# A change to a kernel

A Trainium2 kernel in raw Bass. Each change is traced through the code before it is run; then its result is given, and at the end why.

## The inputs

From the reference program:

~~~python
kernel_name = 'mk_seq_preln_d1_jaxref_r4_8b9ab8'
~~~

The reference program's inputs, by name, type and shape:

~~~text
L0_attn_x: float32 [2, 1024, 512]
L0_attn_Wq: float32 [512, 64]
L0_attn_Wk: float32 [512, 64]
L0_attn_Wv: float32 [512, 128]
L0_attn_Wo: float32 [128, 512]
L0_attn_Wb: float32 [512, 64]
L0_attn_bb: float32 [64]
L0_attn_Wd: float32 [512, 64]
L0_attn_bd: float32 [64]
L0_ffn_w1: float32 [1408, 512]
L0_ffn_w2: float32 [1408, 512]
L0_ffn_w3: float32 [512, 1408]
~~~

## The kernel

This version passes the check below. Parts that the changes do not touch are left out, as marked.

~~~python
import concourse.bass as bass
from concourse import mybir
from contextlib import ExitStack
class Steps:
    def __init__(self):
        self.n = 0
    def next(self):
        self.n += 1
        return self.n
def build_gated_delta_ternary_ffn(nc, x, Wq, Wk, Wv, Wo, Wb, bb, Wd, bd, w1, w2, w3, out):
    f32, f16, u32 = mybir.dt.float32, mybir.dt.float16, mybir.dt.uint32
    ALU, ACT, AX = mybir.AluOpType, mybir.ActivationFunctionType, mybir.AxisListType
    B, T, D = x.shape
    K, V, H = Wq.shape[1], Wv.shape[1], w1.shape[0]
    P = 128
    C = T // P
    DT, HT = D // P, H // P
    G = C // 2
    NL = 7
    FRONT = C - 2
    LN_EPS, Q_EPS = 1e-5, 1e-8
    WN = HT * D
    QU = 4
    SL = WN // QU
    XS = 2048.0
    HS = 64.0
    QS = 3
# ... lines 28 to 33 left out
    with ctx:
        def sb(name, shape, dt=f32):
            return ctx.enter_context(nc.sbuf_tensor(name, shape, dt))
        def pb(name, dt=f32, n=512):
            return ctx.enter_context(nc.psum_tensor(name, [P, n], dt))
        def sem(name):
            return ctx.enter_context(nc.semaphore(name))
        x_sb = sb("x_sb", [P, B, C, D])
        XT = DT * 512
        w_nat = sb("w_nat", [P, 3 * WN + XT])
        nat = [w_nat[:, at:at + WN] for at in (0, WN + XT, 2 * WN + XT)]
# ... lines 45 to 49 left out
        bias = sb("bias", [P, 2])
        store = sb("store", [P, C, 6 * P])
        X = sb("X", [P, NL, 2 * P])
        tot = sb("tot", [P, 2, P])
        tmk = sb("tmk", [P, 2, 2 * 2 * P])
        xn = sb("xn", [P, B, D])
        xn2 = sb("xn2", [P, B, D])
        xs = sb("xs", [P, B, 2, D], f16)
        xnT = sb("xnT", [P, 2, DT, B, P])
        stats, stats2 = sb("stats", [P, B, 6]), sb("stats2", [P, B, 6])
        mv, mv2 = sb("mv", [P, B, 2]), sb("mv2", [P, B, 2])
        ve, rs0, rs1 = sb("ve", [P, B]), sb("rs0", [P, B]), sb("rs1", [P, B])
        rs, rs2 = sb("rs", [P, B]), sb("rs2", [P, B])
        rconst = sb("rconst", [P, 6, B])
        idle = sb("idle", [P, 4 * C])
        ident = sb("ident", [P, P])
        ones = sb("ones", [P, P])
        mask = sb("mask", [P, NL, P // 2])
        sc = sb("sc", [P, B, P])
        abs_part = sb("abs_part", [P, 3, QU])
        abs_sum = sb("abs_sum", [P, 3])
        thr = sb("thr", [P, 2, 3])
        under = sb("under", [P, 3, D], f16)
        q12, q3 = sb("q12", [P, QS, 2, D], f16), sb("q3", [P, QS, D], f16)
        GT = sb("GT", [P, P])
        S = sb("S", [P, V])
        oT = sb("oT", [P, B, P])
# ... lines 77 to 102 left out
        consts = sem("consts")
        resid_ready = sem("resid_ready")
        pool_steps, dve_steps, act_steps = sem("pool_steps"), sem("dve_steps"), sem("act_steps")
        stats_ready, rstd_ready, xn_ready = sem("stats_ready"), sem("rstd_ready"), sem("xn_ready")
        tile_T = sem("tile_T")
        xnT0_ready, xnT1_ready = sem("xnT0_ready"), sem("xnT1_ready")
        proj_done, v_done, v_stored = sem("proj_done"), sem("v_done"), sem("v_stored")
# ... lines 110 to 118 left out
        scores_ready, gt_ready, o_done = sem("scores_ready"), sem("gt_ready"), sem("o_done")
        state_ready, oT_ready, attn_done = sem("state_ready"), sem("oT_ready"), sem("attn_done")
        stats2_ready, rstd2_ready, xn2_ready = sem("stats2_ready"), sem("rstd2_ready"), sem("xn2_ready")
        xhi_ready, xlo_ready, xT_in = sem("xhi_ready"), sem("xlo_ready"), sem("xT_in")
        gate_done, up_done = sem("gate_done"), sem("up_done")
        sig_ready, hid_ready, hi_ready, lo_ready = (sem("sig_ready"), sem("hid_ready"), sem("hi_ready"),
                                                    sem("lo_ready"))
        down_done, y_ready, y_stored = sem("down_done"), sem("y_ready"), sem("y_stored")
        def kept(c, a, b):
            return store[:, c, a * P:b * P]
# ... lines 129 to 132 left out
        def F(c, l):
            return FG(c, l)[:, 0:P]
        def Gk(c, l):
            return FG(c, l)[:, P:2 * P]
        def half(b):
            return slice(b * K, (b + 1) * K)
        def second(ap, l):
            return ap.rearrange("p (n two h) -> p n two h", two=2, h=2 ** l)[:, :, 1, :]
        def level(ap, l):
            return ap.rearrange("p (n h) -> p n h", h=2 ** l)
# ... lines 143 to 151 left out
        def scratch(c):
            return scratch_front if c < FRONT else scratch_tail[c - FRONT]
        def turned(c):
            return (xnT if c < FRONT else xnT_tail)[:, c % 2, :, :, :]
        def t_bank(c, b):
            return bank[b] if c < FRONT else pd
        def z_bank(c):
            return bank[2] if c < FRONT else pd
        def wo_bank(c, b):
            return bank[b] if c < 2 else pab[b]
        UNITS = HT + DT
        PE_AFTER = {"levels": (2, 8), "o": (4, 10), "wo": (5, 11)}
        DVE_AFTER = {"chain0": (0, 6), "chain1": (1, 7), "masks": (2, 8), "state": (4, 10),
                     "norm2": (5, 11), "apply": (6, 12), "xlo": (7, 13)}
        ACT_AFTER = {"gt": (2, 8), "oT": (4, 10), "xhi": (7, 13)}
        TAIL_G = 1
        PE_TAIL = {"turn0": (5, 9), "turn1": (6, 10), "z": (7, 11), "v": (8, 12)}
        ACT_TAIL = {"turned0": (6, 10), "zcopy": (8, 12), "exps": (11, 12)}
        DVE_TAIL = {"mean_var": (2, 5), "norm": (3, 8), "turned1": (7, 11), "gates": (12, 13),
                    "vcopy": (8, 12)}
        W12_AT = {u: (u + 4,) for u in range(HT - 4)}
        W3_AT = {3: (0,), 4: (1,), 5: (2,), 6: (3,), 7: (4, 5), 8: (6, 7), 9: (8, 9), 10: (10,)}
        def stages(after, u):
            return [(s, k) for s in after for k in range(2) if after[s][k] == u]
        def tile(c, b):
            return x_sb[:, b, c, :]
        def xT_tile(c, b):
            at = 2 * (c % 2) + b
            return xT[:, c // 2, :, :, at * P:(at + 1) * P].rearrange("p s t n -> p (s t) n")
        def tiles(ap):
            return ap.rearrange("p (t n) -> p t n", t=DT)
        carried = Steps()
        def carry_wait():
            n = carried.next()
            nc.vector.memset(idle[:, n - 1:n], 0.0)
        block = ctx.enter_context(nc.Block())
        @block.sync
        def _(sp_):
            def load_x(c):
                for b in range(B):
                    sp_.dma_start(x_sb[:, b, c, :], x_v[:, b, c, :]).then_inc(x_in[c], 16)
# ... lines 193 to 220 left out
            load_w(2, 1)
            sp_.dma_start(wo[:, :], Wo).then_inc(wo_in, 16)
            load_x(6)
            load_x(7)
            def turn_x(c):
                for b in range(B):
                    sp_.wait_ge(xlo_ready, B * c + b + 1)
                    sp_.dma_start_transpose(xT_tile(c, b), xs[:, b, :, :].rearrange("p s n -> p (s n)")
                                            ).then_inc(xT_in, 16)
            def turn_w12(j):
                sp_.wait_ge(quantised12, j + 1)
                sp_.dma_start_transpose(w12T[:, :, j * P:(j + 1) * P],
                                        q12[:, j % QS, :, :].rearrange("p a n -> p (a n)")
                                        ).then_inc(w12_in[j % QS], 16)
            def turn_w3(j):
                sp_.wait_ge(quantised3, j + 1)
                sp_.dma_start_transpose(w3T[:, j, :].rearrange("p (t n) -> p t n", t=DT), q3[:, j % QS, :]
                                        ).then_inc(w3_in[j % QS], 16)
            def store_y(g, m):
                sp_.wait_ge(y_ready, 4 * g + m + 1)
                sp_.dma_start(out_v[:, m % 2, 2 * g + m // 2, :],
                              x_sb[:, m % 2, 2 * g + m // 2, :]).then_inc(y_stored, 16)
            turn_x(0)
            turn_w12(0)
            turn_x(1)
            for j in range(1, 4):
                turn_w12(j)
            for g in range(G):
                for u in range(UNITS):
                    if g == 0:
# ... lines 251 to 258 left out
                    if u >= HT:
                        store_y(g, u - HT)
            sp_.wait_ge(y_stored, 16 * 4 * G)
        @block.gpsimd
        def _(pool):
            st = Steps()
            def link(ins):
                ins.then_inc(pool_steps, 1)
                pool.wait_ge(pool_steps, st.next())
            nc.gpsimd.memset(ones[:, :], 1.0)
            for n, value in enumerate((LN_EPS, -0.5, -0.5, 1.5, -0.5 * XS, 1.5 * XS)):
                nc.gpsimd.memset(rconst[:, n, :], value)
            nc.gpsimd.memset(tmk[:, :, :], 1.0)
            nc.gpsimd.memset(sc[:, :, :], 0.0)
            nc.gpsimd.memset(S[:, :], 0.0)
            link(nc.gpsimd.memset(ident[:, :], 0.0))
            nc.gpsimd.affine_select(out=ident[:, :], in_=ident[:, :], compare_op=ALU.not_equal,
                                    fill=1.0, base=0, pattern=[[-1, P]], channel_multiplier=1
                                    ).then_inc(consts, 1)
            def make_masks(levels):
                for l in levels:
                    h, n = 2 ** l, P // 2 ** (l + 1)
                    m = level(mask[:, l, :], l)
                    link(nc.gpsimd.affine_select(out=m, in_=level(ones[:, 0:P // 2], l),
                                                     compare_op=ALU.is_ge, fill=0.0, base=0,
                                                     pattern=[[-2 * h, n], [0, h]], channel_multiplier=1))
                    nc.gpsimd.affine_select(out=m, in_=m, compare_op=ALU.is_gt, fill=0.0, base=h,
                                            pattern=[[2 * h, n], [0, h]], channel_multiplier=-1)
            def rstd(mv, rs, scale, out_sem):
                k = 2 if scale == 1.0 else 4
                def op(out, a, b, alu):
                    return nc.gpsimd.tensor_tensor(out[:, :], a, b, alu)
                link(op(ve, mv[:, :, 1], rconst[:, 0, :], ALU.add))
                link(op(rs0, ve[:, :], rconst[:, 1, :], ALU.pow))
                link(op(rs1, rs0[:, :], rs0[:, :], ALU.mult))
                link(op(rs1, rs1[:, :], ve[:, :], ALU.mult))
                link(op(rs1, rs1[:, :], rconst[:, k, :], ALU.mult))
                link(op(rs1, rs1[:, :], rconst[:, k + 1, :], ALU.add))
                op(rs, rs1[:, :], rs0[:, :], ALU.mult).then_inc(out_sem, 1)
            def norm(c):
                pool.wait_ge(stats_ready, c + 1)
                if c > 0:
                    pool.wait_ge(xn_ready, c)
                rstd(mv, rs, 1.0, rstd_ready)
            def gates(c):
                s = scratch(c)
                pool.wait_ge(z_ready, c + 1)
                pool.wait_ge(u_ready, c + 1)
                nc.gpsimd.tensor_tensor(s.sp[:, 0, :], s.u_1, s.e_d, ALU.subtract)
                link(nc.gpsimd.tensor_tensor(s.sp[:, 1, :], s.z_pos, s.z_ln, ALU.add))
                link(nc.gpsimd.tensor_tensor(s.sp[:, 1, :], s.sp[:, 1, :], s.sp[:, 0, :], ALU.subtract))
                nc.gpsimd.tensor_tensor(kept(c, 2, 3), s.sp[:, 1, :], s.zkd[:, 0, :], ALU.mult)
                nc.gpsimd.tensor_copy(kept(c, 0, 1), s.zqb[:, 0, :])
                pool.wait_ge(beta_ready, c + 1)
                nc.gpsimd.tensor_tensor(kept(c, 1, 2), s.zqb[:, 0, :], kept(c, 3, 4),
                                        ALU.mult).then_inc(stored, 1)
            def fetch(c):
                pool.wait_ge(beta_ready, c + 1)
                if c > 1:
                    pool.wait_ge(state_ready, c - 1)
                for l in range(NL):
                    t = (kept(c, 3, 4) if l == 0 else tot_of(c, l)).rearrange("p (n two) -> p n two", two=2)
                    m = factors(c, l).rearrange("p (a n two) -> p a n two", a=2, two=2)
                    prod = nc.gpsimd.tensor_tensor(tot_of(c, l + 1), t[:, :, 0], t[:, :, 1], ALU.mult)
                    if l < NL - 1:
                        prod.then_inc(pool_steps, 1)
                    nc.gpsimd.tensor_copy(m[:, 0, :, 1], t[:, :, 0])
                    turn = nc.gpsimd.tensor_copy(m[:, 1, :, 0], t[:, :, 1])
                    if l < NL - 1:
                        pool.wait_ge(pool_steps, st.next())
                turn.then_inc(factors_ready, 1)
            def norm2(c):
                pool.wait_ge(stats2_ready, c + 1)
                if c > 0:
                    pool.wait_ge(xn2_ready, c)
                rstd(mv2, rs2, XS, rstd2_ready)
            make_masks(range(4, NL))
            norm(0)
            make_masks(range(2, 4))
            norm(1)
            make_masks(range(2))
            for c in range(FRONT):
                if c + 2 < FRONT:
                    norm(c + 2)
                if c in (1, 2):
                    fetch(c - 1)
                if c == FRONT - 1:
                    norm2(0)
                gates(c)
            norm2(1)
            def low(n):
                pool.wait_ge(hi_ready, n)
                nc.gpsimd.tensor_tensor(hid[:, 1, n - 1, :], hid32[:, (n - 1) % 2, :], hid[:, 0, n - 1, :],
                                        ALU.subtract).then_inc(lo_ready, 1)
            for u in range(UNITS):
                if 1 <= u <= HT:
                    low(u)
                if u in (0, 3):
                    fetch(2 + u // 3)
                if u in (6, 12):
                    norm2(1 + u // 6)
            for g in range(1, G - 1):
                fetch(2 * g + 2)
                if g == TAIL_G:
                    norm(FRONT)
                norm2(2 * g + 2)
                fetch(2 * g + 3)
                if g == TAIL_G:
                    norm(FRONT + 1)
                    norm2(2 * g + 3)
                    gates(FRONT)
                    gates(FRONT + 1)
                else:
                    norm2(2 * g + 3)
        @block.scalar
        def _(act):
            st = Steps()
            def link(ins):
                ins.then_inc(act_steps, 1)
                act.wait_ge(act_steps, st.next())
            nc.scalar.preload_act_table_set("natural_log_exp_and_others")
            def evacuate_T(c):
                act.wait_ge(tile_T, 2 * c + 1)
                if c > 1:
                    act.wait_ge(v_done, c - 1)
                nc.scalar.activation(turned(c)[:, :, 0, :], tiles(t_bank(c, 0)[:, :]), ACT.Copy
                                     ).then_inc(xnT0_ready, 1)
            def zcopy(c):
                s = scratch(c)
                if 0 < c < FRONT:
                    act.wait_ge(stored, c)
                act.wait_ge(proj_done, c + 1)
                z = z_bank(c)[:, :].rearrange("p (a b n) -> p a b n", a=2, b=B)
                for b in range(B):
                    nc.scalar.activation(s.zqb[half(b), :, :], z[0:K, :, b, :], ACT.Copy)
                    copied = nc.scalar.activation(s.zkd[half(b), :, :], z[K:2 * K, :, b, :], ACT.Copy)
                copied.then_inc(z_copied, 1)
            def exps(c):
                s = scratch(c)
                act.wait_ge(z_copied, c + 1)
                nc.scalar.activation(s.z_abs, s.zkd[:, 1, :], ACT.Abs, bias=bias[:, 1:2])
                nc.scalar.activation(s.z_pos, s.zkd[:, 1, :], ACT.Relu, bias=bias[:, 1:2])
                link(nc.scalar.activation(s.e_b, s.zqb[:, 1, :], ACT.Exp, scale=-1.0, bias=bias[:, 0:1]))
                link(nc.scalar.activation(s.e_d, s.z_abs, ACT.Exp, scale=-1.0))
                nc.scalar.activation(s.z_ln, s.e_d, ACT.Ln, bias=ones[:, 0:1]).then_inc(z_ready, 1)
            def absum(i):
                n, q = i // QU, i % QU
                act.wait_ge(w_in[n][q // 2], 16)
                if i > 1:
                    act.wait_ge(abs_done, i - 1)
                nc.scalar.activation(abs_out[:, i % 2, :], nat[n][:, q * SL:(q + 1) * SL], ACT.Abs,
                                     accum_out=abs_part[:, n, q:q + 1]).then_inc(abs_done, 1)
            def attn(s, c):
                if s == "gt":
                    act.wait_ge(levels_done, c + 1)
                    nc.scalar.activation(GT[:, :], gt_at, ACT.Copy).then_inc(gt_ready, 1)
                if s == "oT":
                    act.wait_ge(o_done, c + 1)
                    if c > 0:
                        act.wait_ge(attn_done, c)
                    nc.scalar.activation(oT[:, :, :], oc[:, :].rearrange("p (b n) -> p b n", b=B)[:, :, 0:P],
                                         ACT.Copy).then_inc(oT_ready, 1)
                if s == "xhi":
                    act.wait_ge(xn2_ready, c + 1)
                    if c > 0:
                        act.wait_ge(xT_in, 16 * B * c)
                    for b in range(B):
                        nc.scalar.activation(xs[:, b, 0, :], xn2[:, b, :], ACT.Copy).then_inc(xhi_ready, 1)
            ABS_AT = {0: (0,), 1: (1, 2), 2: (3, 4, 5), 3: (6, 7, 8), 4: (9, 10, 11)}
            act.wait_ge(consts, 1)
            evacuate_T(0)
            act.wait_ge(bias_in, 64)
            link(nc.scalar.activation(bias[:, 0:1], bias[:, 0:1], ACT.Copy, scale=-1.0))
            for c in range(FRONT):
                if c + 1 < FRONT:
                    evacuate_T(c + 1)
                if c == 3:
                    attn("gt", 0)
                if c == 4:
                    attn("gt", 1)
                if c == 5:
                    attn("xhi", 0)
                zcopy(c)
                exps(c)
                if c == 3:
                    attn("oT", 0)
                if c == 4:
                    attn("oT", 1)
                for i in ABS_AT.get(c, ()):
                    absum(i)
            attn("xhi", 1)
            def tail(s, c):
                if s == "turned0":
                    evacuate_T(c)
                if s == "zcopy":
                    zcopy(c)
                if s == "exps":
                    exps(c)
# ... lines 457 to 479 left out
        def _(dve):
            st = Steps()
            def link(ins):
                ins.then_inc(dve_steps, 1)
                dve.wait_ge(dve_steps, st.next())
            def statistics(c, stats, mv, out_sem):
                carry_wait()
                for b in range(B):
                    done = nc.vector.bn_stats(stats[:, b, :], tile(c, b))
                link(done)
                carry_wait()
                for b in range(B):
                    done = nc.vector.bn_aggr(mv[:, b, :], stats[:, b, :])
                done.then_inc(out_sem, 1)
            def normalise(c, xn, mv, rs, out_sem):
                for b in range(B):
                    done = nc.vector.tensor_scalar(xn[:, b, :], tile(c, b), mv[:, b, 0:1], rs[:, b:b + 1],
                                                   ALU.subtract, ALU.mult)
                done.then_inc(out_sem, 1)
            def mean_var(c):
                dve.wait_ge(x_in[c], 32)
                if c > 0:
                    dve.wait_ge(xn_ready, c)
                statistics(c, stats, mv, stats_ready)
            def apply(c):
                dve.wait_ge(rstd_ready, c + 1)
                if c > 0:
                    dve.wait_ge(tile_T, 2 * c)
                normalise(c, xn, mv, rs, xn_ready)
            def evacuate_T(c):
                dve.wait_ge(tile_T, 2 * c + 2)
                if c > 1:
                    dve.wait_ge(v_done, c - 1)
                nc.vector.tensor_copy(turned(c)[:, :, 1, :], tiles(t_bank(c, 1)[:, :])).then_inc(xnT1_ready, 1)
            def vcopy(c):
                dve.wait_ge(v_done, c + 1)
                nc.vector.tensor_copy(kept(c, 4, 6), pd[:, 0:B * V]).then_inc(v_stored, 1)
            def gates(c):
                s = scratch(c)
                dve.wait_ge(z_ready, c + 1)
                nc.vector.tensor_scalar(s.u_1, s.e_d, 1.0, -1.0, ALU.add, ALU.add).then_inc(u_ready, 1)
                link(nc.vector.tensor_scalar(s.e_b, s.e_b, 1.0, None, ALU.add))
                nc.vector.reciprocal(kept(c, 3, 4), s.e_b).then_inc(beta_ready, 1)
            def sum_up():
                dve.wait_ge(abs_done, 3 * QU)
                nc.vector.tensor_reduce(abs_sum[:, :], abs_part[:, :, :], AX.X, ALU.add).then_inc(abs_summed, 1)
            def thresholds():
                dve.wait_ge(sums_spread, 1)
                link(nc.vector.tensor_scalar(thr[:, 0, :], pd[:, 0:3], 0.5 / (H * D), 0.5 * Q_EPS,
                                             ALU.mult, ALU.add))
                nc.vector.tensor_scalar(thr[:, 1, :], thr[:, 0, :], -1.0, None, ALU.mult).then_inc(thr_ready, 1)
                dve.wait_ge(thr_ready, 1)
            def quantise12(j):
                if j > 0:
                    dve.wait_ge(quantised12, j)
                for n in range(2):
                    low = nc.vector.tensor_scalar(under[:, n, :], nat[n][:, j * D:(j + 1) * D],
                                                  thr[:, 1, n:n + 1], None, ALU.is_lt)
                link(low)
                if j >= QS:
                    dve.wait_ge(w12_in[j % QS], 16 * (j // QS))
                for n in range(2):
                    high = nc.vector.scalar_tensor_tensor(q12[:, j % QS, n, :], nat[n][:, j * D:(j + 1) * D],
                                                          thr[:, 0, n:n + 1], under[:, n, :],
                                                          ALU.is_gt, ALU.subtract)
                high.then_inc(quantised12, 1)
            def quantise3(j):
                piece = nat[2].rearrange("p (t r) -> p t r", t=DT)[:, :, j * P:(j + 1) * P]
                if j > 0:
                    dve.wait_ge(quantised3, j)
                link(nc.vector.tensor_scalar(tiles(under[:, 2, :]), piece, thr[:, 1, 2:3], None, ALU.is_lt))
                if j >= QS:
                    dve.wait_ge(w3_in[j % QS], 16 * (j // QS))
                nc.vector.scalar_tensor_tensor(tiles(q3[:, j % QS, :]), piece, thr[:, 0, 2:3],
                                               tiles(under[:, 2, :]), ALU.is_gt,
                                               ALU.subtract).then_inc(quantised3, 1)
            def chain(c, levels):
                for l in levels:
# ... lines 558 to 566 left out
            def attn(s, c):
                if s == "chain0":
                    dve.wait_ge(factors_ready, c + 1)
                    dve.wait_ge(stored, c + 1)
                    if c > 1:
                        dve.wait_ge(o_done, c)
                    chain(c, range(0, 4))
                if s == "chain1":
                    chain(c, range(4, NL))
                if s == "masks":
                    dve.wait_ge(levels_done, c + 1)
                    if c > 0:
                        dve.wait_ge(o_done, c)
                    scores = lev[:, :].rearrange("p (b n) -> p b n", b=B)
                    for l in range(NL):
                        n, h = P // 2 ** (l + 1), 2 ** l
                        link(nc.vector.copy_predicated(
                            sc[:, :, :].rearrange("p b (n two h) -> p b n two h", two=2, h=h)[:, :, :, 1, :],
                            level(mask[:, l, :], l).unsqueeze(1).broadcast_to([P, B, n, h]).bitcast(u32),
                            scores[:, :, l * K:(l + 1) * K].rearrange("p b (n h) -> p b n h", h=h)))
                    dve.wait_ge(gt_ready, c + 1)
                    nc.vector.copy_predicated(
                        sc[:, :, :], ident[:, :].unsqueeze(1).broadcast_to([P, B, P]).bitcast(u32),
                        oc[:, :].rearrange("p (b n) -> p b n", b=B)[:, :, 0:P]).then_inc(scores_ready, 1)
                if s == "state":
                    dve.wait_ge(o_done, c + 1)
                    for b in range(B):
                        done = nc.vector.scalar_tensor_tensor(
                            S[half(b), :], S[half(b), :], tot_of(c, NL)[half(b), :], upd_at[half(b), :],
                            ALU.mult, ALU.add)
                    done.then_inc(state_ready, 1)
                if s == "norm2":
                    dve.wait_ge(attn_done, c + 1)
                    for b in range(B):
                        done = nc.vector.tensor_tensor(tile(c, b), tile(c, b), wo_bank(c, b)[:, :], ALU.add)
                    done.then_inc(resid_ready, 1)
                    dve.wait_ge(resid_ready, c + 1)
                    if c > 0:
                        dve.wait_ge(xn2_ready, c)
                    statistics(c, stats2, mv2, stats2_ready)
                if s == "apply":
                    dve.wait_ge(rstd2_ready, c + 1)
                    if c > 0:
                        dve.wait_ge(xhi_ready, B * c)
                        dve.wait_ge(xlo_ready, B * c)
                    normalise(c, xn2, mv2, rs2, xn2_ready)
                if s == "xlo":
                    if c > 0:
                        dve.wait_ge(xT_in, 16 * B * c)
                    for b in range(B):
                        dve.wait_ge(xhi_ready, B * c + b + 1)
                        nc.vector.tensor_tensor(xs[:, b, 1, :], xn2[:, b, :], xs[:, b, 0, :],
                                                ALU.subtract).then_inc(xlo_ready, 1)
            def tail(s, c):
                if s == "mean_var":
                    mean_var(c)
                if s == "norm":
                    apply(c)
                if s == "turned1":
                    evacuate_T(c)
                if s == "vcopy":
                    vcopy(c)
                if s == "gates":
                    gates(c)
            mean_var(0)
            apply(0)
            mean_var(1)
            evacuate_T(0)
            apply(1)
            for c in range(FRONT):
                if c + 1 < FRONT:
                    evacuate_T(c + 1)
                if c + 2 < FRONT:
                    mean_var(c + 2)
                if c == 2:
                    attn("chain0", 0)
                    attn("chain1", 0)
                if c == 3:
                    attn("masks", 0)
                if c == 4:
                    attn("state", 0)
                    attn("masks", 1)
                    attn("norm2", 0)
                if c == 5:
                    attn("state", 1)
                    attn("apply", 0)
                    attn("xlo", 0)
                if c + 2 < FRONT:
                    apply(c + 2)
                if c == 3:
                    attn("chain0", 1)
                    attn("chain1", 1)
                if c == FRONT - 1:
                    sum_up()
                    attn("norm2", 1)
                    thresholds()
                    quantise12(0)
                vcopy(c)
                gates(c)
            attn("apply", 1)
            attn("xlo", 1)
            for j in range(1, 4):
                quantise12(j)
            def group(g):
                for u in range(UNITS):
                    if u < HT:
# ... lines 673 to 704 left out
        def _(pe):
            pe.wait_ge(consts, 1)
            def transposes(c, b):
                pe.wait_ge(xn_ready, c + 1)
                if c < FRONT:
                    if c > 0:
                        pe.wait_ge((xnT0_ready, xnT1_ready)[b], c)
                elif b == 0:
                    pe.wait_ge(v_stored, c)
                else:
                    pe.wait_ge(xnT0_ready, c + 1)
                for t in range(DT):
                    done = nc.tensor.transpose(t_bank(c, b)[:, t * P:(t + 1) * P], xn[:, b, t * P:(t + 1) * P],
                                               ident[:, :])
                done.then_inc(tile_T, 1)
            def project_z(c):
                pe.wait_ge(xnT0_ready, c + 1)
# ... lines 722 to 788 left out
            def tail(s, c):
                if s == "turn0":
                    transposes(c, 0)
                if s == "turn1":
                    transposes(c, 1)
                if s == "z":
                    project_z(c)
                if s == "v":
                    project_v(c)
# ... lines 798 to 876 left out
_INS = ['L0_attn_x', 'L0_attn_Wq', 'L0_attn_Wk', 'L0_attn_Wv', 'L0_attn_Wo', 'L0_attn_Wb', 'L0_attn_bb',
        'L0_attn_Wd', 'L0_attn_bd', 'L0_ffn_w1', 'L0_ffn_w2', 'L0_ffn_w3']
def kernel(**inputs):
# ... lines 880 to 886 left out
    for name in _INS:
        a = _np.ascontiguousarray(inputs[name])
        arrays[f"in_{name}_dram"] = a
        args.append(nc.dram_tensor(f"in_{name}_dram", a.shape, _mybir.dt.from_np(a.dtype),
                                   kind="ExternalInput").ap())
    x = inputs['L0_attn_x']
    out = nc.dram_tensor("out_0_dram", x.shape, _mybir.dt.float32, kind="ExternalOutput").ap()
# ... lines 894 to 897 left out
~~~

## The check

Each version is built for the chip and then run in the instruction-level simulator with its race detector on. The run must end, and the outputs must be finite and agree with the reference within bounds. A version can fail by a data race, a semaphore race, a deadlock, NaN or inf, wrong values, a read of memory that it has not written, or a refusal by the build. The simulator fills memory that was never written with NaN and refuses most reads of bytes that still belong to an earlier tile.

## Change 1, to the kernel above

~~~diff
--- before.py
+++ after.py
@@ -52,15 +52,15 @@
         X = sb("X", [P, NL, 2 * P])
         tot = sb("tot", [P, 2, P])
         tmk = sb("tmk", [P, 2, 2 * 2 * P])
-        xn = sb("xn", [P, B, D])
+        xn = sb("xn", [P, 2, B, D])
         xn2 = sb("xn2", [P, B, D])
         xs = sb("xs", [P, B, 2, D], f16)
         xnT = sb("xnT", [P, 2, DT, B, P])
-        stats, stats2 = sb("stats", [P, B, 6]), sb("stats2", [P, B, 6])
-        mv, mv2 = sb("mv", [P, B, 2]), sb("mv2", [P, B, 2])
-        ve, rs0, rs1 = sb("ve", [P, B]), sb("rs0", [P, B]), sb("rs1", [P, B])
-        rs, rs2 = sb("rs", [P, B]), sb("rs2", [P, B])
-        rconst = sb("rconst", [P, 6, B])
+        stats, stats2 = sb("stats", [P, C, B, 6]), sb("stats2", [P, C, B, 6])
+        mv, mv2 = sb("mv", [P, C, B, 2]), sb("mv2", [P, C, B, 2])
+        rs0, rs1 = sb("rs0", [P, 2 * C, B]), sb("rs1", [P, 2 * C, 2, B])
+        rs, rs2 = sb("rs", [P, C, B]), sb("rs2", [P, C, B])
+        shift, ve, rconst = sb("shift", [P, C]), sb("ve", [P, 2 * C, B]), sb("rconst", [P, 2, B])
         idle = sb("idle", [P, 4 * C])
         ident = sb("ident", [P, P])
         ones = sb("ones", [P, P])
@@ -69,8 +69,10 @@
         abs_part = sb("abs_part", [P, 3, QU])
         abs_sum = sb("abs_sum", [P, 3])
         thr = sb("thr", [P, 2, 3])
-        under = sb("under", [P, 3, D], f16)
-        q12, q3 = sb("q12", [P, QS, 2, D], f16), sb("q3", [P, QS, D], f16)
+        under12 = sb("under12", [P, 2, D], f16)
+        q12 = sb("q12", [P, QS, 2, D], f16)
+        spare = xn[:, 0, :, :].rearrange("p b d -> p (b d)").bitcast(f16).rearrange("p (s d) -> p s d", d=D)
+        q3, under3 = spare[:, 0:QS, :], spare[:, QS, :]
         GT = sb("GT", [P, P])
         S = sb("S", [P, V])
         oT = sb("oT", [P, B, P])
@@ -103,7 +105,8 @@
         consts = sem("consts")
         resid_ready = sem("resid_ready")
         pool_steps, dve_steps, act_steps = sem("pool_steps"), sem("dve_steps"), sem("act_steps")
-        stats_ready, rstd_ready, xn_ready = sem("stats_ready"), sem("rstd_ready"), sem("xn_ready")
+        stats_ready, rstd_ready = sem("stats_ready"), sem("rstd_ready")
+        xn0_ready, xn1_ready = sem("xn0_ready"), sem("xn1_ready")
         tile_T = sem("tile_T")
         xnT0_ready, xnT1_ready = sem("xnT0_ready"), sem("xnT1_ready")
         proj_done, v_done, v_stored = sem("proj_done"), sem("v_done"), sem("v_stored")
@@ -119,7 +122,8 @@
         scores_ready, gt_ready, o_done = sem("scores_ready"), sem("gt_ready"), sem("o_done")
         state_ready, oT_ready, attn_done = sem("state_ready"), sem("oT_ready"), sem("attn_done")
         stats2_ready, rstd2_ready, xn2_ready = sem("stats2_ready"), sem("rstd2_ready"), sem("xn2_ready")
-        xhi_ready, xlo_ready, xT_in = sem("xhi_ready"), sem("xlo_ready"), sem("xT_in")
+        xhi_ready, xlo0_ready, xlo1_ready, xT_in = (sem("xhi_ready"), sem("xlo0_ready"), sem("xlo1_ready"),
+                                                    sem("xT_in"))
         gate_done, up_done = sem("gate_done"), sem("up_done")
         sig_ready, hid_ready, hi_ready, lo_ready = (sem("sig_ready"), sem("hid_ready"), sem("hi_ready"),
                                                     sem("lo_ready"))
@@ -164,10 +168,11 @@
         DVE_AFTER = {"chain0": (0, 6), "chain1": (1, 7), "masks": (2, 8), "state": (4, 10),
                      "norm2": (5, 11), "apply": (6, 12), "xlo": (7, 13)}
         ACT_AFTER = {"gt": (2, 8), "oT": (4, 10), "xhi": (7, 13)}
+        POOL_AFTER = {"fetch": (0, 3), "norm2": (6, 12), "xlo": (7, 13)}
         TAIL_G = 1
         PE_TAIL = {"turn0": (5, 9), "turn1": (6, 10), "z": (7, 11), "v": (8, 12)}
-        ACT_TAIL = {"turned0": (6, 10), "zcopy": (8, 12), "exps": (11, 12)}
-        DVE_TAIL = {"mean_var": (2, 5), "norm": (3, 8), "turned1": (7, 11), "gates": (12, 13),
+        ACT_TAIL = {"norm0": (4, 5), "turned0": (6, 10), "zcopy": (8, 12), "exps": (11, 12)}
+        DVE_TAIL = {"mean_var": (2, 3), "turned1": (7, 11), "gates": (12, 13),
                     "vcopy": (8, 12)}
         W12_AT = {u: (u + 4,) for u in range(HT - 4)}
         W3_AT = {3: (0,), 4: (1,), 5: (2,), 6: (3,), 7: (4, 5), 8: (6, 7), 9: (8, 9), 10: (10,)}
@@ -224,7 +229,7 @@
             load_x(7)
             def turn_x(c):
                 for b in range(B):
-                    sp_.wait_ge(xlo_ready, B * c + b + 1)
+                    sp_.wait_ge((xlo0_ready, xlo1_ready)[b], c + 1)
                     sp_.dma_start_transpose(xT_tile(c, b), xs[:, b, :, :].rearrange("p s n -> p (s n)")
                                             ).then_inc(xT_in, 16)
             def turn_w12(j):
@@ -242,9 +247,10 @@
                               x_sb[:, m % 2, 2 * g + m // 2, :]).then_inc(y_stored, 16)
             turn_x(0)
             turn_w12(0)
+            turn_w12(1)
             turn_x(1)
-            for j in range(1, 4):
-                turn_w12(j)
+            turn_w12(2)
+            turn_w12(3)
             for g in range(G):
                 for u in range(UNITS):
                     if g == 0:
@@ -266,8 +272,8 @@
                 ins.then_inc(pool_steps, 1)
                 pool.wait_ge(pool_steps, st.next())
             nc.gpsimd.memset(ones[:, :], 1.0)
-            for n, value in enumerate((LN_EPS, -0.5, -0.5, 1.5, -0.5 * XS, 1.5 * XS)):
-                nc.gpsimd.memset(rconst[:, n, :], value)
+            nc.gpsimd.memset(rconst[:, 0, :], LN_EPS)
+            nc.gpsimd.memset(rconst[:, 1, :], -0.5)
             nc.gpsimd.memset(tmk[:, :, :], 1.0)
             nc.gpsimd.memset(sc[:, :, :], 0.0)
             nc.gpsimd.memset(S[:, :], 0.0)
@@ -284,22 +290,25 @@
                                                      pattern=[[-2 * h, n], [0, h]], channel_multiplier=1))
                     nc.gpsimd.affine_select(out=m, in_=m, compare_op=ALU.is_gt, fill=0.0, base=h,
                                             pattern=[[2 * h, n], [0, h]], channel_multiplier=-1)
-            def rstd(mv, rs, scale, out_sem):
-                k = 2 if scale == 1.0 else 4
-                def op(out, a, b, alu):
-                    return nc.gpsimd.tensor_tensor(out[:, :], a, b, alu)
-                link(op(ve, mv[:, :, 1], rconst[:, 0, :], ALU.add))
-                link(op(rs0, ve[:, :], rconst[:, 1, :], ALU.pow))
-                link(op(rs1, rs0[:, :], rs0[:, :], ALU.mult))
-                link(op(rs1, rs1[:, :], ve[:, :], ALU.mult))
-                link(op(rs1, rs1[:, :], rconst[:, k, :], ALU.mult))
-                link(op(rs1, rs1[:, :], rconst[:, k + 1, :], ALU.add))
-                op(rs, rs1[:, :], rs0[:, :], ALU.mult).then_inc(out_sem, 1)
+            def rstd(c, n, mv, rs, scale, after=None):
+                var = mv[:, c, :, 1]
+                link(nc.gpsimd.tensor_tensor(ve[:, n, :], var, rconst[:, 0, :], ALU.add))
+                link(nc.gpsimd.tensor_tensor(rs0[:, n, :], ve[:, n, :], rconst[:, 1, :], ALU.pow))
+                link(nc.gpsimd.tensor_tensor(rs1[:, n, 0, :], rs0[:, n, :], rs0[:, n, :], ALU.mult))
+                link(nc.gpsimd.tensor_tensor(rs1[:, n, 1, :], rs1[:, n, 0, :], ve[:, n, :], ALU.mult))
+                link(nc.gpsimd.tensor_scalar(rs1[:, n, 0, :], rs1[:, n, 1, :], -0.5 * scale, 1.5 * scale,
+                                             ALU.mult, ALU.add))
+                return nc.gpsimd.tensor_tensor(rs[:, c, :], rs1[:, n, 0, :], rs0[:, n, :], ALU.mult)
             def norm(c):
                 pool.wait_ge(stats_ready, c + 1)
-                if c > 0:
-                    pool.wait_ge(xn_ready, c)
-                rstd(mv, rs, 1.0, rstd_ready)
+                link(rstd(c, c, mv, rs, 1.0))
+                nc.gpsimd.tensor_scalar(shift[:, c:c + 1], mv[:, c, 0, 0:1], rs[:, c, 0:1], -1.0,
+                                        ALU.mult, ALU.mult).then_inc(rstd_ready, 1)
+            def apply(c):
+                if c > 1:
+                    pool.wait_ge(tile_T, 2 * c - 2)
+                nc.gpsimd.tensor_scalar(xn[:, c % 2, 1, :], tile(c, 1), mv[:, c, 1, 0:1], rs[:, c, 1:2],
+                                        ALU.subtract, ALU.mult).then_inc(xn1_ready, 1)
             def gates(c):
                 s = scratch(c)
                 pool.wait_ge(z_ready, c + 1)
@@ -329,47 +338,71 @@
                 turn.then_inc(factors_ready, 1)
             def norm2(c):
                 pool.wait_ge(stats2_ready, c + 1)
+                rstd(c, C + c, mv2, rs2, XS).then_inc(rstd2_ready, 1)
+            def attn(s, c):
+                if s == "fetch":
+                    fetch(c)
+                if s == "norm2":
+                    norm2(c)
+                if s == "xlo":
+                    xlo(c)
+            def xlo(c):
                 if c > 0:
-                    pool.wait_ge(xn2_ready, c)
-                rstd(mv2, rs2, XS, rstd2_ready)
-            make_masks(range(4, NL))
-            norm(0)
-            make_masks(range(2, 4))
-            norm(1)
-            make_masks(range(2))
-            for c in range(FRONT):
-                if c + 2 < FRONT:
-                    norm(c + 2)
-                if c in (1, 2):
-                    fetch(c - 1)
-                if c == FRONT - 1:
-                    norm2(0)
-                gates(c)
-            norm2(1)
+                    pool.wait_ge(xT_in, 16 * B * c)
+                pool.wait_ge(xhi_ready, B * c + 1)
+                nc.gpsimd.tensor_tensor(xs[:, 0, 1, :], xn2[:, 0, :], xs[:, 0, 0, :],
+                                        ALU.subtract).then_inc(xlo0_ready, 1)
             def low(n):
                 pool.wait_ge(hi_ready, n)
                 nc.gpsimd.tensor_tensor(hid[:, 1, n - 1, :], hid32[:, (n - 1) % 2, :], hid[:, 0, n - 1, :],
                                         ALU.subtract).then_inc(lo_ready, 1)
+            make_masks(range(5, NL))
+            norm(0)
+            apply(0)
+            make_masks(range(3, 5))
+            norm(1)
+            apply(1)
+            make_masks(range(3))
+            norm(2)
+            apply(2)
+            gates(0)
+            norm(3)
+            apply(3)
+            fetch(0)
+            gates(1)
+            norm(4)
+            apply(4)
+            fetch(1)
+            gates(2)
+            norm(5)
+            apply(5)
+            gates(3)
+            gates(4)
+            norm2(0)
+            xlo(0)
+            gates(5)
+            norm2(1)
+            xlo(1)
             for u in range(UNITS):
                 if 1 <= u <= HT:
                     low(u)
-                if u in (0, 3):
-                    fetch(2 + u // 3)
-                if u in (6, 12):
-                    norm2(1 + u // 6)
+                for s, k in stages(POOL_AFTER, u):
+                    attn(s, 2 + k)
             for g in range(1, G - 1):
                 fetch(2 * g + 2)
                 if g == TAIL_G:
-                    norm(FRONT)
+                    for k in range(2):
+                        norm(FRONT + k)
+                        apply(FRONT + k)
+                fetch(2 * g + 3)
                 norm2(2 * g + 2)
-                fetch(2 * g + 3)
+                xlo(2 * g + 2)
+                norm2(2 * g + 3)
                 if g == TAIL_G:
-                    norm(FRONT + 1)
-                    norm2(2 * g + 3)
                     gates(FRONT)
+                xlo(2 * g + 3)
+                if g == TAIL_G:
                     gates(FRONT + 1)
-                else:
-                    norm2(2 * g + 3)
         @block.scalar
         def _(act):
             st = Steps()
@@ -383,6 +416,12 @@
                     act.wait_ge(v_done, c - 1)
                 nc.scalar.activation(turned(c)[:, :, 0, :], tiles(t_bank(c, 0)[:, :]), ACT.Copy
                                      ).then_inc(xnT0_ready, 1)
+            def apply(c):
+                act.wait_ge(rstd_ready, c + 1)
+                if c > 1:
+                    act.wait_ge(tile_T, 2 * c - 3)
+                nc.scalar.activation(xn[:, c % 2, 0, :], tile(c, 0), ACT.Identity, scale=rs[:, c, 0:1],
+                                     bias=shift[:, c:c + 1]).then_inc(xn0_ready, 1)
             def zcopy(c):
                 s = scratch(c)
                 if 0 < c < FRONT:
@@ -419,35 +458,59 @@
                     nc.scalar.activation(oT[:, :, :], oc[:, :].rearrange("p (b n) -> p b n", b=B)[:, :, 0:P],
                                          ACT.Copy).then_inc(oT_ready, 1)
                 if s == "xhi":
-                    act.wait_ge(xn2_ready, c + 1)
                     if c > 0:
                         act.wait_ge(xT_in, 16 * B * c)
                     for b in range(B):
+                        act.wait_ge(xn2_ready, B * c + b + 1)
                         nc.scalar.activation(xs[:, b, 0, :], xn2[:, b, :], ACT.Copy).then_inc(xhi_ready, 1)
-            ABS_AT = {0: (0,), 1: (1, 2), 2: (3, 4, 5), 3: (6, 7, 8), 4: (9, 10, 11)}
             act.wait_ge(consts, 1)
-            evacuate_T(0)
+            apply(0)
             act.wait_ge(bias_in, 64)
             link(nc.scalar.activation(bias[:, 0:1], bias[:, 0:1], ACT.Copy, scale=-1.0))
-            for c in range(FRONT):
-                if c + 1 < FRONT:
-                    evacuate_T(c + 1)
-                if c == 3:
-                    attn("gt", 0)
-                if c == 4:
-                    attn("gt", 1)
-                if c == 5:
-                    attn("xhi", 0)
-                zcopy(c)
-                exps(c)
-                if c == 3:
-                    attn("oT", 0)
-                if c == 4:
-                    attn("oT", 1)
-                for i in ABS_AT.get(c, ()):
-                    absum(i)
+            evacuate_T(0)
+            apply(1)
+            evacuate_T(1)
+            absum(0)
+            apply(2)
+            zcopy(0)
+            evacuate_T(2)
+            exps(0)
+            absum(1)
+            absum(2)
+            apply(3)
+            zcopy(1)
+            evacuate_T(3)
+            exps(1)
+            absum(3)
+            absum(4)
+            absum(5)
+            apply(4)
+            zcopy(2)
+            evacuate_T(4)
+            exps(2)
+            attn("gt", 0)
+            absum(6)
+            absum(7)
+            apply(5)
+            zcopy(3)
+            evacuate_T(5)
+            attn("oT", 0)
+            exps(3)
+            absum(8)
+            absum(9)
+            attn("gt", 1)
+            zcopy(4)
+            attn("oT", 1)
+            exps(4)
+            absum(10)
+            absum(11)
+            attn("xhi", 0)
+            zcopy(5)
+            exps(5)
             attn("xhi", 1)
             def tail(s, c):
+                if s == "norm0":
+                    apply(c)
                 if s == "turned0":
                     evacuate_T(c)
                 if s == "zcopy":
@@ -485,27 +548,15 @@
             def statistics(c, stats, mv, out_sem):
                 carry_wait()
                 for b in range(B):
-                    done = nc.vector.bn_stats(stats[:, b, :], tile(c, b))
+                    done = nc.vector.bn_stats(stats[:, c, b, :], tile(c, b))
                 link(done)
                 carry_wait()
                 for b in range(B):
-                    done = nc.vector.bn_aggr(mv[:, b, :], stats[:, b, :])
-                done.then_inc(out_sem, 1)
-            def normalise(c, xn, mv, rs, out_sem):
-                for b in range(B):
-                    done = nc.vector.tensor_scalar(xn[:, b, :], tile(c, b), mv[:, b, 0:1], rs[:, b:b + 1],
-                                                   ALU.subtract, ALU.mult)
+                    done = nc.vector.bn_aggr(mv[:, c, b, :], stats[:, c, b, :])
                 done.then_inc(out_sem, 1)
             def mean_var(c):
                 dve.wait_ge(x_in[c], 32)
-                if c > 0:
-                    dve.wait_ge(xn_ready, c)
                 statistics(c, stats, mv, stats_ready)
-            def apply(c):
-                dve.wait_ge(rstd_ready, c + 1)
-                if c > 0:
-                    dve.wait_ge(tile_T, 2 * c)
-                normalise(c, xn, mv, rs, xn_ready)
             def evacuate_T(c):
                 dve.wait_ge(tile_T, 2 * c + 2)
                 if c > 1:
@@ -533,25 +584,25 @@
                 if j > 0:
                     dve.wait_ge(quantised12, j)
                 for n in range(2):
-                    low = nc.vector.tensor_scalar(under[:, n, :], nat[n][:, j * D:(j + 1) * D],
+                    low = nc.vector.tensor_scalar(under12[:, n, :], nat[n][:, j * D:(j + 1) * D],
                                                   thr[:, 1, n:n + 1], None, ALU.is_lt)
                 link(low)
                 if j >= QS:
                     dve.wait_ge(w12_in[j % QS], 16 * (j // QS))
                 for n in range(2):
                     high = nc.vector.scalar_tensor_tensor(q12[:, j % QS, n, :], nat[n][:, j * D:(j + 1) * D],
-                                                          thr[:, 0, n:n + 1], under[:, n, :],
+                                                          thr[:, 0, n:n + 1], under12[:, n, :],
                                                           ALU.is_gt, ALU.subtract)
                 high.then_inc(quantised12, 1)
             def quantise3(j):
                 piece = nat[2].rearrange("p (t r) -> p t r", t=DT)[:, :, j * P:(j + 1) * P]
                 if j > 0:
                     dve.wait_ge(quantised3, j)
-                link(nc.vector.tensor_scalar(tiles(under[:, 2, :]), piece, thr[:, 1, 2:3], None, ALU.is_lt))
+                link(nc.vector.tensor_scalar(tiles(under3), piece, thr[:, 1, 2:3], None, ALU.is_lt))
                 if j >= QS:
                     dve.wait_ge(w3_in[j % QS], 16 * (j // QS))
                 nc.vector.scalar_tensor_tensor(tiles(q3[:, j % QS, :]), piece, thr[:, 0, 2:3],
-                                               tiles(under[:, 2, :]), ALU.is_gt,
+                                               tiles(under3), ALU.is_gt,
                                                ALU.subtract).then_inc(quantised3, 1)
             def chain(c, levels):
                 for l in levels:
@@ -601,27 +652,25 @@
                         done = nc.vector.tensor_tensor(tile(c, b), tile(c, b), wo_bank(c, b)[:, :], ALU.add)
                     done.then_inc(resid_ready, 1)
                     dve.wait_ge(resid_ready, c + 1)
-                    if c > 0:
-                        dve.wait_ge(xn2_ready, c)
                     statistics(c, stats2, mv2, stats2_ready)
                 if s == "apply":
                     dve.wait_ge(rstd2_ready, c + 1)
                     if c > 0:
                         dve.wait_ge(xhi_ready, B * c)
-                        dve.wait_ge(xlo_ready, B * c)
-                    normalise(c, xn2, mv2, rs2, xn2_ready)
+                        dve.wait_ge(xlo0_ready, c)
+                        dve.wait_ge(xlo1_ready, c)
+                    for b in range(B):
+                        nc.vector.tensor_scalar(xn2[:, b, :], tile(c, b), mv2[:, c, b, 0:1], rs2[:, c, b:b + 1],
+                                                ALU.subtract, ALU.mult).then_inc(xn2_ready, 1)
                 if s == "xlo":
                     if c > 0:
                         dve.wait_ge(xT_in, 16 * B * c)
-                    for b in range(B):
-                        dve.wait_ge(xhi_ready, B * c + b + 1)
-                        nc.vector.tensor_tensor(xs[:, b, 1, :], xn2[:, b, :], xs[:, b, 0, :],
-                                                ALU.subtract).then_inc(xlo_ready, 1)
+                    dve.wait_ge(xhi_ready, B * c + 2)
+                    nc.vector.tensor_tensor(xs[:, 1, 1, :], xn2[:, 1, :], xs[:, 1, 0, :],
+                                            ALU.subtract).then_inc(xlo1_ready, 1)
             def tail(s, c):
                 if s == "mean_var":
                     mean_var(c)
-                if s == "norm":
-                    apply(c)
                 if s == "turned1":
                     evacuate_T(c)
                 if s == "vcopy":
@@ -629,44 +678,49 @@
                 if s == "gates":
                     gates(c)
             mean_var(0)
-            apply(0)
             mean_var(1)
             evacuate_T(0)
-            apply(1)
-            for c in range(FRONT):
-                if c + 1 < FRONT:
-                    evacuate_T(c + 1)
-                if c + 2 < FRONT:
-                    mean_var(c + 2)
-                if c == 2:
-                    attn("chain0", 0)
-                    attn("chain1", 0)
-                if c == 3:
-                    attn("masks", 0)
-                if c == 4:
-                    attn("state", 0)
-                    attn("masks", 1)
-                    attn("norm2", 0)
-                if c == 5:
-                    attn("state", 1)
-                    attn("apply", 0)
-                    attn("xlo", 0)
-                if c + 2 < FRONT:
-                    apply(c + 2)
-                if c == 3:
-                    attn("chain0", 1)
-                    attn("chain1", 1)
-                if c == FRONT - 1:
-                    sum_up()
-                    attn("norm2", 1)
-                    thresholds()
-                    quantise12(0)
-                vcopy(c)
-                gates(c)
+            evacuate_T(1)
+            mean_var(2)
+            vcopy(0)
+            evacuate_T(2)
+            gates(0)
+            mean_var(3)
+            vcopy(1)
+            evacuate_T(3)
+            gates(1)
+            mean_var(4)
+            attn("chain0", 0)
+            attn("chain1", 0)
+            vcopy(2)
+            evacuate_T(4)
+            gates(2)
+            mean_var(5)
+            attn("masks", 0)
+            attn("chain0", 1)
+            attn("chain1", 1)
+            vcopy(3)
+            evacuate_T(5)
+            attn("state", 0)
+            gates(3)
+            attn("norm2", 0)
+            attn("masks", 1)
+            vcopy(4)
+            attn("state", 1)
+            gates(4)
+            sum_up()
+            attn("apply", 0)
+            thresholds()
+            attn("xlo", 0)
+            attn("norm2", 1)
+            quantise12(0)
+            vcopy(5)
+            gates(5)
             attn("apply", 1)
+            quantise12(1)
             attn("xlo", 1)
-            for j in range(1, 4):
-                quantise12(j)
+            quantise12(2)
+            quantise12(3)
             def group(g):
                 for u in range(UNITS):
                     if u < HT:
@@ -705,7 +759,7 @@
         def _(pe):
             pe.wait_ge(consts, 1)
             def transposes(c, b):
-                pe.wait_ge(xn_ready, c + 1)
+                pe.wait_ge((xn0_ready, xn1_ready)[b], c + 1)
                 if c < FRONT:
                     if c > 0:
                         pe.wait_ge((xnT0_ready, xnT1_ready)[b], c)
@@ -714,7 +768,7 @@
                 else:
                     pe.wait_ge(xnT0_ready, c + 1)
                 for t in range(DT):
-                    done = nc.tensor.transpose(t_bank(c, b)[:, t * P:(t + 1) * P], xn[:, b, t * P:(t + 1) * P],
+                    done = nc.tensor.transpose(t_bank(c, b)[:, t * P:(t + 1) * P], xn[:, c % 2, b, t * P:(t + 1) * P],
                                                ident[:, :])
                 done.then_inc(tile_T, 1)
             def project_z(c):
~~~

### Trace

1. The diff, in order.
   - Buffers: `xn` becomes two slots by `c % 2`. `stats`, `mv`, `rs`, `ve`, `rs0`, `rs1` get a slot per tile. `shift` is new. `under` is split into `under12` and `under3`. `q3` and `under3` move into `xn[:, 0]`, viewed as f16.
   - Semaphores: `xn_ready` becomes `xn0_ready`/`xn1_ready`, and `xlo_ready` becomes `xlo0_ready`/`xlo1_ready`. `xn2_ready` now rises twice per tile.
   - Tables: `POOL_AFTER` and "norm0" are added, and `DVE_TAIL` is altered.
   - Sync: the transposes are reordered.
   - Pool: shorter `rstd`, plus `shift`, `apply` (b=1), `xlo` (b=0) and a new order.
   - ACT: `apply` (b=0) and a new order.
   - DVE: the normalise for `xn` is dropped and the order is new.
   - PE: waits and `xn` index only.
   - Left out: PE's front order, `chain`, `factors`, `bank_free`, and the DVE and ACT group bodies.

2. Sizes. XT = DT*512 and the 512-wide banks give D=512, DT=4. `load_x(7)` gives C=8, FRONT=6, G=4. `W3_AT` covers j 0..10, so HT=11 and UNITS=15. Slot 0 of `xn` is 2*512*4 = 4096 B, which is 2048 f16, or 4 rows of 512: `q3` takes rows 0-2 and `under3` row 3. Bytes per partition: `xn` +4096, `under` -1024, `q3` -3072, net 0. The small buffers add about 1.5 KiB. The total cannot be formed from the printed lines. `idle`: 16 `statistics` calls use two columns each, 32 = 4*C.

3. New operands. `rs1` index n reaches C+7 = 15 < 16. The newly written Pool `tensor_scalar` has f32 [P,1] scalars or immediates, all in SBUF. Scaled: (ve·rs0²)(-0.5s)+1.5s, times rs0, the old formula. `shift` = mean·rs·(-1), so Identity gives x·rs − mean·rs. The Trainium skill's ScalarE page says cheap functions such as copy and identity are in every table set, so the preload covers it. `rs` is linked before `shift` reads it; `rstd_ready` follows `shift`.

4. Is an `xn` slot rewritten while PE still reads it? `tile_T` counts c0b0=1, c0b1=2, c1b0=3. ACT waits `2 * c - 3`: c=2 gives 1 (c0b0), c=4 gives 5 (c2b0), c=7 gives 11 (c5b0). Pool waits `2 * c - 2`: c=2 gives 2, c=7 gives 12 (c5b1). Each is the reader of the same half two tiles back. PE waits `(xn0_ready, xn1_ready)[b], c + 1`, each with a single incrementing engine. That closes both directions.

5. Is `tile(c, b)` safe now that ACT and Pool read it? Load: `x_in` → DVE → `stats_ready` → Pool → `rstd_ready` → ACT. Overwrite in "norm2" waits `attn_done`, which lies behind the projection of that tile and so behind `xn0_ready`/`xn1_ready`. Ordered.

6. Does `q3` collide with `xn`? First write: quantise3(0) at group 0, u=3. DVE's `evacuate_T(4)` waited `tile_T` 10, the last front read of slot 0. Next writer: apply(6). Pool reaches it after `stats_ready` 7, which DVE raises at g=1, u=2, after its group 0 work on the down-projection results. ACT reaches it at g=1, u=4, behind PE's gate matmuls of group 1. PE's down matmuls of group 0 read all of `w3T`, so they need every `w3_in` first. The exact PE lines are left out, but those reads must already be guarded. Inside group 0, `quantised3` ≥ j protects `under3` and `w3_in[j % QS]` protects the row.

7. `xn2` and `xs`. DVE apply(c) waits `xhi_ready` 2c, `xlo0_ready` c, `xlo1_ready` c: all three readers of tile c-1. ACT waits `xn2_ready` 2c+b+1. Pool `xlo` waits `xhi_ready` 2c+1 and `xT_in` 32c; DVE waits 2c+2. `turn_x` waits the matching half. Can `xT_in` 32c be met by tile c's own transposes? They wait `xlo0_ready`/`xlo1_ready`, each behind `xT_in` 32c, so no.

8. Removed waits: `xn_ready` in `norm`, `mean_var`; `xn2_ready` in `norm2` on Pool and DVE. They guarded single-slot `mv`, `rs`, `stats`, which are now per tile. Nothing is left for them to protect.

9. Front order, deadlock, first trips. mean_var 0,1 → Pool norm/apply 0,1 → ACT apply 0,1 → evacuations. apply(2) on both precedes gates(0); DVE mean_var(2) precedes vcopy(0). ACT zcopy(1) needs `stored` 1: Pool gates(0) needs ACT exps(0), earlier, and DVE gates(0), after `evacuate_T(2)`, whose inputs are ready. norm(3) needs mean_var(3), right after gates(0).

10. Middle. DVE chain0(0) needs fetch(0), which follows norm(3)/apply(3): ready. masks 0 needs ACT gt 0, which precedes apply(5). ACT `oT` 0 precedes exps(3), and needs o(0), hence masks 0, earlier on DVE. DVE state 0 precedes gates(3): no loop. DVE norm2(0) now precedes masks 1. Could PE place wo(0) after o(1)? Those lines are left out. ACT's `oT` 1 waits `attn_done` 1, which suits wo(0) first but does not prove it. This remains open.

11. Last front trips. `oT` 1 needs o(1), hence masks 1, before state 1. exps(4) follows, DVE gates(4), absum 11, `sum_up`. Pool norm2(0) follows gates(4); DVE apply 0, xhi 0, both xlo 0. thresholds precedes vcopy(5), as before, so the `pd` use keeps its order. Sync needs `quantised12` 2 before turn_x(1): quantise12(1) precedes DVE xlo 1. quantise12(3) waits the first transpose, already issuable.

12. Groups. Group 0 Pool u=7: low(7), then xlo(2), which needs ACT xhi at u=7, DVE apply at u=6 and Pool norm2 at u=6. `hid32` item 8 reuses the slot of item 6, already lowered. Group 1: norm(7) needs mean_var at u=3; fetch(5) then arrives before chain0 at u=6. fetch(5) waits `state_ready` 4, from group 0. norm2(5) precedes gates(6), so DVE apply at u=12 is not blocked; xlo(5) follows ACT u=13. Group 2: fetch(7) waits `state_ready` 6 and `beta_ready` 8, both from group 1. xlo covers c=0..7 across these loops.

13. Weighing. No printed line yields a certain fault. The riskiest new access is apply(6) over the `q3` bytes; `stats_ready` and PE's in-order group 1 work close it. The residual risk is the hidden PE order against norm2(0) before masks 1, and SBUF space. The forecast is a pass.

Verdict before the run: it passes the check (chance of passing: 81 in 100).

### Result

The version passed the check.

## Why change 1 passed

A near version deadlocked:

~~~text
DeadlockException: Deadlock detected!
simulate(): machine quiescent with 41 timeline(s) still parked — deadlock:
  core 0 I-1097: parked on SemWait { wait: SyncWait { sync_type: semaphore, id: 124, ant_name: Some("rstd_ready"), wait_mode: sem_ge_imm, wait_value: Some(8), wait_reg: None }, receive_overhead_ns: 4 }
  core 0 I-153: parked on SemWait { wait: SyncWait { sync_type: semaphore, id: 163, ant_name: Some("xlo0_ready"), wait_mode: sem_ge_imm, wait_value: Some(5), wait_reg: None }, receive_overhead_ns: 0 }
[cut]
~~~

From that version to this one:

~~~diff
--- before.py
+++ after.py
@@ -390,9 +390,12 @@
                     attn(s, 2 + k)
             for g in range(1, G - 1):
-                for s, k in (("fetch", 0), ("norm2", 0), ("xlo", 0), ("fetch", 1)):
-                    attn(s, 2 * g + 2 + k)
-                    if g == TAIL_G and s == "fetch":
+                fetch(2 * g + 2)
+                if g == TAIL_G:
+                    for k in range(2):
                         norm(FRONT + k)
                         apply(FRONT + k)
+                fetch(2 * g + 3)
+                norm2(2 * g + 2)
+                xlo(2 * g + 2)
                 norm2(2 * g + 3)
                 if g == TAIL_G:
~~~

It could most easily have broken in the Pool order of group 1. `ACT_TAIL` puts "norm0" at units 4 and 5, so ACT's `apply(7)` waits `rstd_ready` 8. `ACT_AFTER` puts "xhi" of tile 4 at unit 7, later on that in-order queue. Pool's `xlo(4)` waits `xhi_ready` 2\*4+1 = 9, so `norm(7)` must be issued before `xlo(4)`.

The passing version does this: `for k in range(2):` issues `norm(FRONT + k)` and `apply(FRONT + k)` for both tiles right after `fetch(2 * g + 2)`, ahead of `xlo(2 * g + 2)`.

The near version walked `(("fetch", 0), ("norm2", 0), ("xlo", 0), ("fetch", 1))` and ran `norm(7)` only after the second fetch, behind `xlo(4)`. Pool then waits for ACT's xhi and ACT waits for Pool's `norm(7)`. The message agrees: one park is `rstd_ready` at 8, which only ACT's `apply(7)` requests, and another is `xlo0_ready` at 5, Sync's `turn_x(4)`.

The deciding rule, that a queue's later instruction cannot pass a parked wait, comes from the printed waits and the message. ACT's group body is left out, so the units are read from the tables.

On a chip. No chip run of this version is shown, and a pass in the simulator leaves that open.

The trace in hindsight. The forecast was right. Step 12 covered the deciding place, noting "norm(7) needs mean_var at u=3", but never paired ACT's `apply(7)` at unit 5 with `xlo(4)`'s need for xhi at unit 7. The ordering that prevents the deadlock was therefore not named. Step 13 named the `q3` overlap as the riskiest access instead.



Step 6 rested on left-out PE lines ("must already be guarded"), and step 10 left open whether wo(0) comes before o(1). Step 4's counts assume PE's left-out transpose order. The pass settles, in the simulator, the doubts over `q3` and wo(0), and that the build finds space.

To carry over. When work moves onto another in-order engine, list for each wait the producer's position on its own queue, and check pairs of engines that wait on each other: here `norm(7)` had to precede `xlo(4)` on Pool because ACT's `apply(7)` precedes its xhi for tile 4.
